# A change to a kernel

A Trainium2 kernel in Tile for eight cores. Each change is traced through the code before it is run; then its result is given, and at the end why.

## The inputs

From the reference program:

~~~python
kernel_name = 'mk_seq_preln_d1_jaxref_r8_d914cf'
_drawn_inputs = setup_float32
def setup_float32(seed: int=0):
    np.random.seed(seed)
    _w = jnp.asarray
    def _L0_attn_setup():
        import jax, jax.numpy as jnp
        import numpy as np
        N_HEADS = 16
        HEAD_DIM = 64
        DIM = 128
        BATCH = 2
        SEQ = 256
        key = jax.random.key(0)
        ks = jax.random.split(key, 6)
        hd = N_HEADS * HEAD_DIM
        scale_in = 1.0 / np.sqrt(DIM)
        scale_out = 1.0 / np.sqrt(hd)
        return {'x': jax.random.normal(ks[0], (BATCH, SEQ, DIM), dtype=jnp.float32), 'Wq': jax.random.normal(ks[1], (DIM, hd), dtype=jnp.float32) * scale_in, 'Wk': jax.random.normal(ks[2], (DIM, hd), dtype=jnp.float32) * scale_in, 'Wv': jax.random.normal(ks[3], (DIM, hd), dtype=jnp.float32) * scale_in, 'Wo': jax.random.normal(ks[4], (hd, DIM), dtype=jnp.float32) * scale_out, 'bo': jnp.zeros((DIM,), dtype=jnp.float32)}
    _L0_attn_in = _L0_attn_setup()
    def _L0_ffn_setup():
        import jax, jax.numpy as jnp
        import numpy as np
        NUM_EXPERTS = 160
        TOP_K = 8
        ROUTED_SCALE = 2.5
        HIDDEN = 128
        INTER = 64
        key = jax.random.key(0)
        ks = jax.random.split(key, 7)
        B, S = (1, 256)
        return {'hidden_states': jax.random.normal(ks[0], (B, S, HIDDEN), dtype=jnp.float32), 'router_w': jax.random.normal(ks[1], (NUM_EXPERTS, HIDDEN), dtype=jnp.float32) * 0.02, 'expert_bias': jnp.zeros((NUM_EXPERTS,), dtype=jnp.float32), 'w_gate': jax.random.normal(ks[2], (NUM_EXPERTS, INTER, HIDDEN), dtype=jnp.float32) * 0.02, 'w_down': jax.random.normal(ks[3], (NUM_EXPERTS, HIDDEN, INTER), dtype=jnp.float32) * 0.02, 'w_gate_shared': jax.random.normal(ks[4], (INTER, HIDDEN), dtype=jnp.float32) * 0.02, 'w_down_shared': jax.random.normal(ks[5], (HIDDEN, INTER), dtype=jnp.float32) * 0.02}
    _L0_ffn_in = _L0_ffn_setup()
    _d = {'L0_attn_x': _L0_attn_in['x'], 'L0_attn_Wq': _L0_attn_in['Wq'], 'L0_attn_Wk': _L0_attn_in['Wk'], 'L0_attn_Wv': _L0_attn_in['Wv'], 'L0_attn_Wo': _L0_attn_in['Wo'], 'L0_attn_bo': _L0_attn_in['bo'], 'L0_ffn_router_w': _L0_ffn_in['router_w'], 'L0_ffn_expert_bias': _L0_ffn_in['expert_bias'], 'L0_ffn_w_gate': _L0_ffn_in['w_gate'], 'L0_ffn_w_down': _L0_ffn_in['w_down'], 'L0_ffn_w_gate_shared': _L0_ffn_in['w_gate_shared'], 'L0_ffn_w_down_shared': _L0_ffn_in['w_down_shared']}
    _x0 = _d['L0_attn_x']
    _d['L0_attn_x'] = jax.random.normal(jax.random.fold_in(jax.random.key(0), 1), (16, 256, 128), dtype=_x0.dtype)
    del _x0
    return _d
def setup_float32(seed=0):
    import zlib
    import numpy as np
    out = dict(_drawn_inputs(seed))
    spreads = {'L0_attn_bo': (0.0, 0.1), 'L0_ffn_expert_bias': (0.0, 0.578)}
    factors = {'L0_ffn_router_w': 3.685,
     'L0_ffn_w_gate': 3.522,
     'L0_ffn_w_down': 3.508,
     'L0_ffn_w_gate_shared': 3.117,
     'L0_ffn_w_down_shared': 3.07}
    for name, (base, spread) in spreads.items():
        noise = np.random.default_rng([zlib.crc32(name.encode()), seed]).standard_normal(out[name].shape)
        drawn = base * np.exp(spread * noise) if base else spread * noise
        out[name] = jnp.asarray(drawn.astype(out[name].dtype))
    for name, factor in factors.items():
        out[name] = (out[name] * factor).astype(out[name].dtype)
    return out
def setup_inputs():
    return {k: jnp.asarray(v).astype(jnp.bfloat16) for k, v in setup_float32(0).items()}
~~~

## The kernel

This version passes the check below.

~~~python
import re
import concourse.bass as bass
from concourse import mybir
from concourse.masks import make_identity
BF = mybir.dt.bfloat16
F32 = mybir.dt.float32
ACTF = mybir.ActivationFunctionType
ALU = mybir.AluOpType
AX = mybir.AxisListType
ORDER = """
Ln1 xT0 Lo1 xTc0 k02 q03 k02e k00 Lm1 v01 q03e v11 k00e v01e wg1 v11e q01 wg1e q00 q01e k01 q00e v10 k01e wd0 k03 v10e wd0e A1 A5 k03e E1
xT1 wg0 xTc1 q02 wg0e E5 q13 k10 A7 k10e q13e sw A0 E7 swc q12 k13 q12e E0 v00 A3 k13e v21 q02e A4 v00e E3 k12 v21e wd1 B1 k12e A2 E4 B5
wd1e B0 Na1 Na5 B3 E2 Nb1 A10 Na0 Nb5 v31 Na3 Nb0 E10 B4 Nb3 A15 Na4 B2 Nb4 v31e q10 Na2 A6 E15 Nb2 q11 q10e T0 E6 q11e B10 k11 T0e A12 A11
k11e E12 B15 O0 Na10 Na15 Nb10 E11 v20 Nb15 A13 X0 v30 La0 E13 B7 B11 v30e A9 v20e A14 Na11 Na7 B6 Nb11 E9 Lb0 B13 Nb7 B12 Na13 E14 Na6 R0
Na12 A8 Nb13 Nb6 B9 E8 Rc0 Nb12 T1 Na9 Nb9 S10 L0 G0 Ss0 T1e B8 Lg0 G1 Na8 Ka0 O1 Th0 Nb8 Pb0 B14 gt0 X1 U0 S20 T2 Kb0 gs0 C0 U1 Sx0 G2 Na14
C0e U2 G3 FLa Nb14 U3 G4 La1 T3 T2e U4 G5 T3e O2 U5 Lb1 O3 M0 G6 X2 X3 R1 G7 La2 U6 D0 Rc1 M1 U7 FLb L1 S11 G8 FLc Lg1 D1 M2 Ss1 Th1 G9 U8
Ka1 D2 M3 Pb1 S21 G10 U9 Kb1 D3 Sx1 M4 U10 C1 G11 Lb2 C1e D4 M5 gt1 U11 G12 gs1 R2 D5 U12 M6 G13 Rc2 M7 D6 U13 S12 La3 G14 Ss2 L2 M8 D7 U14
G15 Lg2 M9 Th2 D8 Pb2 Lb3 U15 G16 Ka2 R3 D9 M10 U16 G17 Kb2 F0 D10 gt2 Rc3 U17 M11 G18 gs2 S13 C2 U18 D11 C2e M12 G19 Ss3 L3 G20 M13 U19 D12
Lg3 M14 U20 S23 S22 G21 Ka3 D13 Th3 U21 Sx3 D14 Sx2 M15 G22 gt3 Pb3 M16 G23 U22 D15 gs3 D16 U23 M17 G24 Kb3 D17 M18 U24 G25 M19 C3 D18 U25
M20 G26 C3e D19 M21 U26 G27 F1 M22 D20 U27 G28 M23 D21 U28 G29 M24 D22 U29 D23 M25 G30 M26 G31 U30 D24 D25 U31 M27 G32 M28 D26 U32 G33 M29
D27 U33 G34 M30 D28 U34 D29 M31 D30 F2 M32 G35 G36 M33 U35 D31 D32 U36 M34 G37 M35 D33 U37 G38 M36 D34 U38 G39 M37 D35 U39 D36 M38 D37 M39
D38 D39 F3
"""
ENG = dict(p.split(":") for p in """
q00e:A k00e:D q01e:D k01e:D q02e:A k02e:A q03e:A k03e:D v00e:D v01e:A v10e:D v11e:D q10e:D k10e:D q11e:D k11e:D q12e:D k12e:D q13e:A k13e:D
v20e:A v21e:D v30e:D v31e:A wg0e:D wd0e:A wg1e:A wd1e:D T0e:D C0e:D T1e:D C1e:D T2e:D C2e:D T3e:D C3e:A
""".split())
SHIFT = 40.0
MESH = ("core_a", "core_b", "hbm")
def input_shard_spec():
    return {
        "L0_attn_x": (MESH, None, None),
        "L0_ffn_w_gate": (MESH, None, None),
        "L0_ffn_w_down": (MESH, None, None),
    }
def kernel(tc, ins, outs):
    nc = tc.nc
    x_in = ins["L0_attn_x"]
    out = outs[0]
    NT, NB, H, D, E, NP = 4, 2, 16, 64, 160, 8
    groups = [list(range(8))]
    from contextlib import ExitStack
    ctx = ExitStack()
    with ctx:
        const = ctx.enter_context(tc.tile_pool(name="const", bufs=1))
        work = ctx.enter_context(tc.tile_pool(name="work", bufs=2))
        pexp = ctx.enter_context(tc.tile_pool(name="pexp", bufs=5))
        cbp = ctx.enter_context(tc.tile_pool(name="cbp", bufs=12))
        moe = ctx.enter_context(tc.tile_pool(name="moe", bufs=3))
        dram = ctx.enter_context(tc.tile_pool(name="dram", bufs=1, space=bass.MemoryType.DRAM))
        ps2 = ctx.enter_context(tc.tile_pool(name="ps2", bufs=2, space=bass.MemoryType.PSUM))
        ps1 = ctx.enter_context(tc.tile_pool(name="ps1", bufs=4, space=bass.MemoryType.PSUM))
        eps = const.tile([128, 1], F32, name="eps")
        sq = const.tile([128, 1], F32, name="sq")
        nc.vector.memset(eps[:], 1e-5)
        nc.scalar.activation(sq[:], eps[:], ACTF.Sqrt)
        x_sb = const.tile([128, NT, 128], BF, name="x_sb")
        nc.sync.dma_start(out=x_sb[:, 0:2, :].rearrange("p t d -> p (t d)"), in_=x_in[0, :, :].rearrange("(p t) d -> p (t d)", t=2))
        nc.scalar.dma_start(out=x_sb[:, 2:4, :], in_=x_in[1, :, :].rearrange("(t p) d -> p t d", t=2))
        wq = const.tile([128, 1024], BF, name="wq")
        wk = const.tile([128, 1024], BF, name="wk")
        wv = const.tile([128, 1024], BF, name="wv")
        nc.scalar.dma_start(out=wq[:], in_=ins["L0_attn_Wq"][:, :])
        nc.sync.dma_start(out=wk[:], in_=ins["L0_attn_Wk"][:, :])
        nc.scalar.dma_start(out=wv[:], in_=ins["L0_attn_Wv"][:, :])
        wg_n = const.tile([128, 10, 128], BF, name="wg_n")
        nc.sync.dma_start(out=wg_n[:], in_=ins["L0_ffn_w_gate"][:, :, :].rearrange("e i h -> (e i) h").rearrange("(p f) h -> p f h", f=10))
        wd_n = const.tile([128, 20, 64], BF, name="wd_n")
        nc.sync.dma_start(out=wd_n[:], in_=ins["L0_ffn_w_down"][:, :, :].rearrange("e h i -> h e i"))
        bo_b = const.tile([128, 128], BF, name="bo_b")
        nc.sync.dma_start(out=bo_b[:], in_=ins["L0_attn_bo"][:].partition_broadcast(128))
        rw_a = const.tile([128, 128], BF, name="rw_a")
        rw_b = const.tile([128, 128], BF, name="rw_b")
        nc.sync.dma_start(out=rw_a[:], in_=ins["L0_ffn_router_w"][0:128, :])
        nc.gpsimd.memset(rw_b[:], 0.0)
        nc.sync.dma_start(out=rw_b[0:32, :], in_=ins["L0_ffn_router_w"][128:160, :])
        wo = const.tile([128, 8, 128], BF, name="wo")
        nc.sync.dma_start(out=wo[:], in_=ins["L0_attn_Wo"][:, :].rearrange("(k p) d -> p k d", p=128))
        wgs = const.tile([128, 128], BF, name="wgs")
        wds = const.tile([128, 128], BF, name="wds")
        nc.gpsimd.memset(wgs[64:128, :], 0.0)
        nc.gpsimd.memset(wds[:, 64:128], 0.0)
        nc.sync.dma_start(out=wgs[0:64, :], in_=ins["L0_ffn_w_gate_shared"][:, :])
        nc.sync.dma_start(out=wds[:, 0:64], in_=ins["L0_ffn_w_down_shared"][:, :])
        eb_b = const.tile([128, E], BF, name="eb_b")
        nc.sync.dma_start(out=eb_b[:], in_=ins["L0_ffn_expert_bias"][:].partition_broadcast(128))
        ident = const.tile([128, 128], BF, name="ident")
        make_identity(nc, ident[:])
        mhalf = const.tile([128, NT], F32, name="mhalf")
        warm = const.tile([128, 512], BF, name="warm")
        va = [[const.tile([128, 8, 65], BF, name=f"va{t}{h}") for h in range(2)] for t in range(NT)]
        xn = const.tile([128, NT, 128], BF, name="xn")
        xnT = [const.tile([128, 256], BF, name=f"xnT{b}") for b in range(NB)]
        wmine = [const.tile([128, 10, 128], BF, name=f"wmine{h}") for h in range(2)]
        wallg = const.tile([128, 8, 1280], BF, name="wallg")
        walld = const.tile([128, 8, 1280], BF, name="walld")
        qT = [[const.tile([128, 2, 256], BF, name=f"qT{b}{h}") for h in range(4)] for b in range(NB)]
        kT = [[const.tile([128, 2, 256], BF, name=f"kT{b}{h}") for h in range(4)] for b in range(NB)]
        xb = [const.tile([128, 128], F32, name=f"xb{g}") for g in range(NT)]
        smallT = const.tile([128, 4, 128], BF, name="smallT")
        x1 = [const.tile([128, 128], F32, name=f"x1{g}") for g in range(NT)]
        gs = [const.tile([128, 1], F32, name=f"gs{g}") for g in range(NT)]
        x2T = [const.tile([128, 128], BF, name=f"x2T{g}") for g in range(NT)]
        rcs = const.tile([128, NT, H], F32, name="rcs")
        ob = [const.tile([128, 2, 128], BF, name=f"ob{b}") for b in range(NB)]
        oall = [const.tile([128, 8, 256], BF, name="oall0")] + [const.tile([64, 8, 2, 128], BF, name=f"oall{i}") for i in (1, 2)]
        cw0 = const.tile([128, 208], BF, name="cw0")
        nc.gpsimd.memset(cw0[:, 160:208], 0.0)
        cdr = [dram.tile([E, 128], BF, name=f"cdr{g}") for g in range(1, NT)]
        cbq = []
        ones = const.tile([128, 128], BF, name="ones")
        good = const.tile([128, 2], BF, name="good")
        goods = const.tile([128, 8, 2], BF, name="goods")
        flag = const.tile([1, 1], mybir.dt.int32, name="flag")
        DQ = [nc.sync]
        st = {}
        def ln_stats(src, n, root=False):
            stt = work.tile([128, n, 6], F32, name="ln_st", tag="ln_st")
            for i in range(n):
                nc.vector.bn_stats(out=stt[:, i, :], in_=src[:, i, :])
            return ln_rest(stt, n, root)
        def ln_rest(stt, n, root=False):
            mv = work.tile([128, n, 2], F32, name="ln_mv", tag="ln_mv")
            for i in range(n):
                nc.vector.bn_aggr(out=mv[:, i, :], in_=stt[:, i, :])
            if root:
                sd = work.tile([128, n], F32, name="ln_sd", tag="ln_sd")
                nc.scalar.activation(sd[:], mv[:, :, 1], ACTF.Sqrt, bias=eps[:])
                return mv, sd
            ve = work.tile([128, n], F32, name="ln_ve", tag="ln_ve")
            nc.vector.tensor_scalar_add(ve[:], mv[:, :, 1], 1e-5)
            rs = work.tile([128, n], F32, name="ln_rs", tag="ln_rs")
            nc.gpsimd.tensor_tensor(out=rs[:], in0=ve[:], in1=mhalf[:, 0:n], op=ALU.pow)
            return mv, rs
        def ln_apply(src, dst, n, mv, rs, eng=nc.vector):
            for i in range(n):
                eng.tensor_scalar(
                    out=dst[:, i, :],
                    in0=src[:, i, :],
                    scalar1=mv[:, i, 0:1],
                    scalar2=rs[:, i : i + 1],
                    op0=ALU.subtract,
                    op1=ALU.mult,
                )
        def evac(n, dst, src):
            if ENG[n] == "A":
                nc.scalar.copy(dst, src)
            else:
                nc.vector.tensor_copy(dst, src)
        def Ln(b):
            stt = st["ln1"] = work.tile([128, 2, 6], F32, name="ln_st", tag="ln_st")
            for i in range(2):
                nc.vector.bn_stats(out=stt[:, i, :], in_=x_sb[:, 2 + i, :])
        def Lo(b):
            st["ln1"] = ln_rest(st["ln1"], 2)
            for i in range(NT):
                nc.gpsimd.tensor_tensor(out=xb[i][:], in0=x_sb[:, i, :], in1=bo_b[:], op=ALU.add)
        def Lm(b):
            ln_apply(x_sb[:, 2:4, :], xn[:, 2:4, :], 2, *st.pop("ln1"))
        def xT(b):
            pt = st["xT", b] = ps1.tile([128, 256], BF, name="pt", tag="one")
            for i in range(2):
                nc.tensor.transpose(pt[:, i * 128 : (i + 1) * 128], xn[:, 2 * b + i, :], ident[:])
        def xTc(b):
            nc.vector.tensor_copy(xnT[b][:], st.pop(("xT", b))[:])
        def q(b, u, w=wq, key="q"):
            ps = st[key, b, u] = ps1.tile([128, 2, 256], F32, name="qk", tag="one")
            for j in range(2):
                p = 2 * u + j
                nc.tensor.matmul(ps[:, j, :], lhsT=w[:, p * 128 : (p + 1) * 128], rhs=xnT[b][:], start=True, stop=True)
        def k(b, u):
            q(b, u, wk, "k")
        def qe(b, u):
            evac(f"q{b}{u}e", qT[b][u][:], st.pop(("q", b, u))[:])
        def ke(b, u):
            evac(f"k{b}{u}e", kT[b][u][:], st.pop(("k", b, u))[:])
        def v(t, h):
            ps = st["v", t, h] = ps1.tile([128, 512], F32, name="vv", tag="one")
            tt = t % 2 * 128
            nc.tensor.matmul(ps[:], lhsT=xnT[t // 2][:, tt : tt + 128], rhs=wv[:, h * 512 : (h + 1) * 512], start=True, stop=True)
        def ve(t, h):
            evac(f"v{t}{h}e", va[t][h][:, :, 0:64], st.pop(("v", t, h))[:].rearrange("p (h d) -> p h d", d=64))
        def wg(h):
            pw = st["wg", h] = ps1.tile([128, 5, 128], BF, name="pw", tag="one")
            for i in range(5):
                nc.tensor.transpose(pw[:, i, :], wg_n[:, 5 * h + i, :], ident[:])
        def wd(h):
            pw = st["wd", h] = ps1.tile([128, 5, 128], BF, name="pw", tag="one")
            for i in range(5):
                t = 5 * h + i
                nc.tensor.transpose(pw[:, i, :], wd_n[:, 2 * t : 2 * t + 2, :].rearrange("p a i -> p (a i)"), ident[:])
        def wge(h):
            view = wmine[0][:].rearrange("p k f -> p (k f)").rearrange("p (q f) -> p f q", f=10)
            evac(f"wg{h}e", view[:, 5 * h : 5 * h + 5, :], st.pop(("wg", h))[:])
            gather("g")
        def wde(h):
            evac(f"wd{h}e", wmine[1][:, 5 * h : 5 * h + 5, :], st.pop(("wd", h))[:])
            gather("d")
        def gather(which):
            st["n", which] = st.get(("n", which), 0) + 1
            for i, (w, dst) in enumerate((("g", wallg), ("d", walld))):
                if st.get(("n", w)) == 2 and (w == "g" or st.get(("n", "g")) == 3):
                    st["n", w] = 3
                    with tc.collective(replica_groups=groups, shared_outs=[dst[:]], sems=1) as cc:
                        (recv,) = cc.sems
                        inc = cc.remote_dma_broadcast_einops(
                            dst[:], wmine[i][:].rearrange("p k f -> p (k f)"), remote_sem=recv, repeat="R p f -> S p R f"
                        )
                        cc.wait_inc(recv, inc, acquire=[dst[:]])
        def sw():
            pr = st["sw"] = ps1.tile([128, 4, 128], BF, name="pr", tag="one")
            for i, w in enumerate((rw_a, rw_b, wgs, wds)):
                nc.tensor.transpose(pr[:, i, :], w[:], ident[:])
        def swc():
            pr = st.pop("sw")
            nc.vector.tensor_copy(smallT[:], pr[:])
        def A(n):
            g, u = divmod(n, 4)
            b, it = divmod(g, 2)
            ps = st["A", n] = ps2.tile([128, 2, 512], F32, name="s_ji", tag="two")
            for pp in range(2):
                for jt in range(2):
                    for o in range(2):
                        r = slice(64 * o, 64 * o + 64)
                        c0 = (2 * pp + jt) * 128
                        nc.tensor.matmul(
                            ps[:, o, c0 : c0 + 128],
                            lhsT=kT[b][u][r, pp, jt * 128 : jt * 128 + 128],
                            rhs=qT[b][u][r, pp, it * 128 : it * 128 + 128],
                            start=True,
                            stop=True,
                        )
        def E_(n):
            e = st["E", n] = pexp.tile([128, 2, 512], BF, name="pT", tag="pT")
            nc.scalar.activation(e[:], st.pop(("A", n))[:], ACTF.Exp, scale=0.125, bias=-SHIFT)
        def B(n):
            g, u = divmod(n, 4)
            b, it = divmod(g, 2)
            e = st.pop(("E", n))
            po = st["B", n] = ps1.tile([128, 4, 65], F32, name="po", tag="one")
            for c in range(4):
                pp, o = divmod(c, 2)
                h = 4 * u + c
                for jt in range(2):
                    c0 = (2 * pp + jt) * 128
                    nc.tensor.matmul(
                        po[:, c, :],
                        lhsT=e[:, o, c0 : c0 + 128],
                        rhs=va[2 * b + jt][h // 8][:, h % 8, :],
                        start=(jt == 0),
                        stop=(jt == 1),
                    )
        def Na(n):
            g, u = divmod(n, 4)
            nc.vector.reciprocal(rcs[:, g, 4 * u : 4 * u + 4].unsqueeze(2), st["B", n][:, :, 64:65])
        def Nb(n):
            g, u = divmod(n, 4)
            if ("at", g) not in st:
                st["at", g] = work.tile([128, 1024], BF, name="a_sb", tag="a_sb", bufs=4)
            nc.vector.tensor_tensor(
                out=st["at", g][:, u * 256 : (u + 1) * 256].rearrange("p (c d) -> p c d", d=64),
                in0=st.pop(("B", n))[:, :, 0:64],
                in1=rcs[:, g, 4 * u : 4 * u + 4].unsqueeze(2).to_broadcast([128, 4, 64]),
                op=ALU.mult,
            )
        def T(g):
            pa = st["T", g] = ps1.tile([128, 8, 128], BF, name="pa", tag="one")
            at = st.pop(("at", g))
            for i in range(8):
                nc.tensor.transpose(pa[:, i, :], at[:, i * 128 : (i + 1) * 128], ident[:])
        def Te(g):
            st["aT", g] = work.tile([128, 8, 128], BF, name="aT", tag="aT")
            evac(f"T{g}e", st["aT", g][:], st.pop(("T", g))[:])
        def O(g):
            aT = st.pop(("aT", g))
            pw_ = st["O", g] = ps1.tile([128, 128], F32, name="pwo", tag="one")
            for i in range(8):
                nc.tensor.matmul(pw_[:], lhsT=aT[:, i, :], rhs=wo[:, i, :], start=(i == 0), stop=(i == 7))
        def X(g):
            nc.vector.tensor_tensor(out=x1[g][:], in0=st.pop(("O", g))[:], in1=xb[g][:], op=ALU.add)
        def La(g):
            st["ln", g] = ln_stats(x1[g][:].unsqueeze(1), 1)
        def Lb(g):
            x2 = st["x2", g] = work.tile([128, 1, 128], BF, name="x2", tag="x2")
            ln_apply(x1[g][:].unsqueeze(1), x2, 1, *st.pop(("ln", g)))
        def R(g):
            pt = st["R", g] = ps1.tile([128, 128], BF, name="pt2", tag="one")
            nc.tensor.transpose(pt[:], st.pop(("x2", g))[:, 0, :], ident[:])
        def Rc(g):
            nc.vector.tensor_copy(x2T[g][:], st.pop(("R", g))[:])
        def L(g):
            pl = st["L", g] = ps1.tile([128, E], F32, name="pl", tag="one")
            nc.tensor.matmul(pl[:], lhsT=x2T[g][:], rhs=smallT[:].rearrange("p a f -> p (a f)")[:, 0:E], start=True, stop=True)
        def Lg(g):
            lg = st["lg", g] = work.tile([128, E], F32, name="lg", tag="lg")
            nc.vector.tensor_tensor(out=lg[:], in0=st.pop(("L", g))[:], in1=eb_b[:], op=ALU.add)
        def Th(g):
            th = st["th", g] = work.tile([128, E], F32, name="th", tag="th")
            nc.scalar.activation(th[:], st["lg", g][:], ACTF.Tanh, scale=0.5)
        def Pb(g):
            pb = st["pb", g] = work.tile([128, E], F32, name="pb", tag="pb")
            nc.scalar.activation(pb[:], st.pop(("th", g))[:], ACTF.Copy, scale=0.5, bias=0.5)
        def Ka(g):
            lg = st["lg", g]
            t8 = st["t8", g] = work.tile([128, 8], F32, name="t8", tag="t8")
            nc.vector.max(out=t8[:], in_=lg[:])
            rep = st["rep", g] = work.tile([128, E], F32, name="rep", tag="rep")
            nc.vector.match_replace(out=rep[:], in_to_replace=t8[:], in_values=lg[:], imm_value=-3.0e38)
        def Kb(g):
            rep, pb = st.pop(("rep", g)), st.pop(("pb", g))
            cw = st["cw", g] = cw0 if g == 0 else work.tile([128, E], BF, name="cw", tag="cw")
            if g == 0:
                view = cw[:, 0:160].rearrange("p (k q a) -> p a q k", a=2, q=10)
            else:
                view = cw[:].rearrange("p (q a k) -> p a q k", a=2, q=10)
            for a in range(2):
                nc.vector.scalar_tensor_tensor(
                    out=view[:, a, :, :],
                    in0=rep[:].rearrange("p (q k a) -> p q k a", k=8, a=2)[:, :, :, a],
                    scalar=-2.9e38,
                    in1=pb[:].rearrange("p (q k a) -> p q k a", k=8, a=2)[:, :, :, a],
                    op0=ALU.is_lt,
                    op1=ALU.mult,
                )
        def gt(g):
            t = st["gt", g] = work.tile([128, 8], F32, name="gtt", tag="gtt")
            nc.scalar.activation(t[:], st["t8", g][:], ACTF.Tanh, scale=0.5)
        def gs_(g):
            t = st.pop(("gt", g))
            nc.vector.tensor_scalar(out=t[:], in0=t[:], scalar1=0.5, scalar2=0.5, op0=ALU.mult, op1=ALU.add)
            nc.vector.tensor_reduce(out=gs[g][:], in_=t[:], op=ALU.add, axis=AX.X)
            nc.vector.tensor_scalar(out=gs[g][:], in0=gs[g][:], scalar1=1e-9, scalar2=0.4, op0=ALU.add, op1=ALU.mult)
            nc.vector.reciprocal(gs[g][:], gs[g][:])
        def C(g):
            cw = st.pop(("cw", g))
            if g == 0:
                pc = st["C", g] = ps1.tile([68, 8, 128], BF, name="pc", tag="one")
                for i in range(8):
                    nc.tensor.transpose(pc[:, i, :], cw[:, 20 * i : 20 * i + 68], ident[:])
            else:
                pc = st["C", g] = ps1.tile([80, 2, 128], BF, name="pc", tag="one")
                for i in range(2):
                    nc.tensor.transpose(pc[:, i, :], cw[:, 80 * i : 80 * i + 80], ident[:])
        def Ce(g):
            pc = st.pop(("C", g))
            if g == 0:
                crow = work.tile([20, 8, 128], BF, name="crow", tag="crow", bufs=1)
                evac(f"C{g}e", crow[:], pc[0:20, :, :])
                st["crow", g] = crow[:].rearrange("(q a) k t -> q a (k t)", a=2)
            else:
                c80 = work.tile([80, 2, 128], BF, name="c80", tag="c80")
                evac(f"C{g}e", c80[:], pc[:])
                DQ[-1].dma_start(out=cdr[g - 1][:].rearrange("(h r) t -> r h t", h=2), in_=c80[:])
                st["crow", g] = cdr[g - 1][:].rearrange("(q a k) t -> q a (k t)", a=2, k=8)
            spread()
        def spread():
            while len(cbq) < 40 and ("crow", len(cbq) // 10) in st and len(cbq) - pos["m"] < 12:
                crow, qq = st["crow", len(cbq) // 10], len(cbq) % 10
                cbt = cbp.tile([128, 8, 128], BF, name="cbt", tag="cbt")
                src = crow[qq].unsqueeze(1).to_broadcast([2, 64, 1024])
                DQ[-1].dma_start(out=cbt[:].rearrange("p k t -> p (k t)"), in_=src)
                cbq.append(cbt)
        def S1(g):
            z = st["S1", g] = ps1.tile([128, 128], F32, name="zs", tag="one")
            nc.tensor.matmul(z[:], lhsT=smallT[:, 2, :], rhs=x2T[g][:], start=True, stop=True)
        def Ss(g):
            s = st["ss", g] = moe.tile([128, 128], BF, name="ss", tag="ss", bufs=2)
            nc.scalar.activation(s[:], st.pop(("S1", g))[:], ACTF.Silu)
        def S2(g):
            ph = st["S2", g] = ps1.tile([128, 128], F32, name="ph", tag="one")
            nc.tensor.matmul(ph[:], lhsT=st.pop(("ss", g))[:], rhs=smallT[:, 3, :], start=True, stop=True)
        def Sx(g):
            nc.vector.tensor_tensor(out=x1[g][:], in0=st.pop(("S2", g))[:], in1=x1[g][:], op=ALU.add)
        def G(i):
            g, c = divmod(i, 10)
            z = st["z", i] = ps2.tile([128, 8, 128], F32, name="z", tag="two")
            for j in range(8):
                r, kk = divmod(8 * c + j, 10)
                nc.tensor.matmul(z[:, j, :], lhsT=wallg[:, r, kk * 128 : (kk + 1) * 128], rhs=x2T[g][:], start=True, stop=True)
        def U(i):
            s = st["s", i] = moe.tile([128, 8, 128], BF, name="s", tag="s", bufs=12)
            nc.scalar.activation(s[:], st.pop(("z", i))[:], ACTF.Silu)
        def M(i):
            hw = st["hw", i] = moe.tile([128, 8, 128], BF, name="hw", tag="hw")
            nc.vector.tensor_tensor(out=hw[:], in0=st.pop(("s", i))[:], in1=cbq[i][:], op=ALU.mult)
            pos["m"] = i + 1
            spread()
        def D_(i):
            g, c = divmod(i, 10)
            if c == 0:
                st["acc", g] = ps1.tile([128, 128], F32, name="acc", tag="one")
            hw = st.pop(("hw", i))
            for j in range(8):
                r, kk = divmod(8 * c + j, 10)
                nc.tensor.matmul(
                    st["acc", g][:],
                    lhsT=hw[:, j, :],
                    rhs=walld[:, r, kk * 128 : (kk + 1) * 128],
                    start=(c == 0 and j == 0),
                    stop=(c == 9 and j == 7),
                )
        def F(g):
            b, it = divmod(g, 2)
            nc.vector.scalar_tensor_tensor(
                out=ob[b][:, it, :], in0=st.pop(("acc", g))[:], scalar=gs[g][:], in1=x1[g][:], op0=ALU.mult, op1=ALU.add
            )
            if g == 0:
                return
            if g == 1:
                src, dst, pat = ob[0][:].rearrange("p a f -> p (a f)"), oall[0], "R p f -> S p R f"
                to = out[:, :, :].rearrange("(r b) (p t) d -> b p r (t d)", b=2, t=2)[0]
            else:
                src, dst, pat = ob[1][:, it, :], oall[g - 1], "R (p t) f -> S p R t f"
                to = out[:, :, :].rearrange("(r b) (i p t) d -> b i p r (t d)", b=2, i=2, t=2)[1, it]
            frm = dst[:] if g == 1 else dst[:].rearrange("p r t f -> p r (t f)")
            with tc.collective(replica_groups=groups, shared_outs=[dst[:]], sems=1) as cc:
                (recv,) = cc.sems
                inc = cc.remote_dma_broadcast_einops(dst[:], src, remote_sem=recv, repeat=pat, **({} if g == 1 else {"sizes": {"t": 2}}))
                cc.wait_inc(recv, inc, acquire=[dst[:]])
            (DQ[-1] if g == 3 else nc.gpsimd).dma_start(out=to, in_=frm)
        def FLa():
            mm = work.tile([128, 2], F32, name="mm", tag="mm")
            flat = rcs[:].rearrange("p g h -> p (g h)")
            nc.vector.tensor_reduce(out=mm[:, 0:1], in_=flat, op=ALU.max, axis=AX.X)
            nc.vector.tensor_reduce(out=mm[:, 1:2], in_=flat, op=ALU.min, axis=AX.X)
            nc.vector.tensor_scalar(out=mm[:, 0:1], in0=mm[:, 0:1], scalar1=2.0**90, scalar2=None, op0=ALU.is_le)
            nc.vector.scalar_tensor_tensor(
                out=good[:, 0:1], in0=mm[:, 1:2], scalar=2.0**-100, in1=mm[:, 0:1], op0=ALU.is_ge, op1=ALU.mult
            )
            with tc.collective(replica_groups=groups, shared_outs=[goods[:]], sems=1) as cc:
                (recv,) = cc.sems
                inc = cc.remote_dma_broadcast_einops(goods[:], good[:], remote_sem=recv, repeat="R p f -> S p R f")
                cc.wait_inc(recv, inc, acquire=[goods[:]])
        def FLb():
            pf = st["FL"] = ps1.tile([128, 16], F32, name="pf", tag="one")
            nc.tensor.matmul(pf[:], lhsT=ones[:], rhs=goods[:].rearrange("p r f -> p (r f)"), start=True, stop=True)
        def FLc():
            cnt = work.tile([1, 1], F32, name="cnt", tag="cnt")
            nc.vector.tensor_reduce(out=cnt[:], in_=st.pop("FL")[0:1, :], op=ALU.add, axis=AX.X)
            nc.vector.tensor_scalar(out=flag[:], in0=cnt[:], scalar1=1023.5, scalar2=None, op0=ALU.is_lt)
        def safe_attention(g):
            b, it = divmod(g, 2)
            at = st["at", g] = work.tile([128, 1024], BF, name="a_sb", tag="a_sb", bufs=4)
            for p in range(8):
                ps = ps2.tile([128, 2, 512], F32, name="s_ij", tag="two")
                for o in range(2):
                    r = slice(64 * o, 64 * o + 64)
                    nc.tensor.matmul(
                        ps[:, o, 0:256],
                        lhsT=qT[b][p // 2][r, p % 2, it * 128 : it * 128 + 128],
                        rhs=kT[b][p // 2][r, p % 2, :],
                        start=True,
                        stop=True,
                    )
                mx = work.tile([128, 2], F32, name="mx", tag="mx")
                nc.vector.tensor_reduce(out=mx[:], in_=ps[:, :, 0:256], op=ALU.max, axis=AX.X)
                nc.vector.tensor_scalar_mul(mx[:], mx[:], -0.125)
                e = pexp.tile([128, 2, 512], BF, name="pT", tag="pT")
                for o in range(2):
                    nc.scalar.activation(e[:, o, 0:256], ps[:, o, 0:256], ACTF.Exp, scale=0.125, bias=mx[:, o : o + 1])
                pe = ps1.tile([128, 4, 128], BF, name="pe", tag="one")
                for o in range(2):
                    for jt in range(2):
                        nc.tensor.transpose(pe[:, 2 * o + jt, :], e[:, o, jt * 128 : jt * 128 + 128], ident[:])
                eT = pexp.tile([128, 2, 512], BF, name="pT", tag="pT")
                nc.vector.tensor_copy(eT[:, 0, :], pe[:].rearrange("p a t -> p (a t)"))
                po = ps1.tile([128, 2, 65], F32, name="po", tag="one")
                for o in range(2):
                    h = 2 * p + o
                    for jt in range(2):
                        c0 = (2 * o + jt) * 128
                        nc.tensor.matmul(
                            po[:, o, :],
                            lhsT=eT[:, 0, c0 : c0 + 128],
                            rhs=va[2 * b + jt][h // 8][:, h % 8, :],
                            start=(jt == 0),
                            stop=(jt == 1),
                        )
                rc = work.tile([128, 2, 1], F32, name="rc", tag="rc")
                nc.vector.reciprocal(rc[:], po[:, :, 64:65])
                nc.vector.tensor_tensor(
                    out=at[:, p * 128 : (p + 1) * 128].rearrange("p (c d) -> p c d", d=64),
                    in0=po[:, :, 0:64],
                    in1=rc[:].to_broadcast([128, 2, 64]),
                    op=ALU.mult,
                )
        def redo():
            for key in [kk for kk in st if isinstance(kk, tuple) and kk[0] == "crow"]:
                st.pop(key)
            cbq.clear()
            DQ.append(nc.gpsimd)
            pos["m"] = 0
            for g in range(NT):
                safe_attention(g)
                for name in "T Te O X La Lb R Rc L Lg Th Pb Ka Kb C Ce S1 Ss S2 Sx gt gs".split():
                    stage[name](g)
                for i in range(10 * g, 10 * g + 10):
                    for name in "GUMD":
                        stage[name](i)
                F(g)
        pos = {"m": 0}
        stage = {
            "xT": xT, "xTc": xTc, "q": q, "k": k, "v": v, "qe": qe, "ke": ke, "ve": ve, "wg": wg, "wd": wd, "wge": wge, "wde": wde,
            "sw": sw, "swc": swc, "A": A, "E": E_, "B": B, "Na": Na, "Nb": Nb, "T": T, "Te": Te, "O": O, "X": X, "La": La, "Lb": Lb, "R": R,
            "Rc": Rc, "L": L, "Lg": Lg, "Th": Th, "Pb": Pb, "Ka": Ka, "Kb": Kb, "gt": gt, "gs": gs_, "C": C, "Ce": Ce, "S1": S1,
            "Ss": Ss, "S2": S2, "Sx": Sx, "G": G, "U": U, "M": M, "D": D_, "F": F,
        }
        stage |= {"Ln": Ln, "Lo": Lo, "Lm": Lm, "FLa": FLa, "FLb": FLb, "FLc": FLc}
        def run(name):
            m = re.fullmatch(r"(S[12]|[A-Za-z]+)(\d*)(e?)", name)
            fn, num, tail = m.groups()
            args = [int(c) for c in num] if fn in ("q", "k", "v") else [int(num)] if num else []
            stage[fn + tail](*args)
        EN = mybir.EngineType
        with tc.manual_schedule(engines={EN.PE, EN.Activation, EN.DVE}):
            V, S = nc.vector.tensor_copy, nc.scalar.copy
            nc.vector.memset(mhalf[:], -0.5)
            nc.vector.memset(ones[:], 1.0)
            nc.vector.memset(good[:], 0.0)
            nc.vector.memset(warm[:], 0.0)
            for t in range(NT):
                for h in range(2):
                    nc.vector.memset(va[t][h][:, :, 64:65], 1.0)
            pwarm = ps2.tile([128, 2, 512], F32, name="pwarm", tag="two")
            for i in range(7):
                nc.tensor.matmul(pwarm[:, 0, :], lhsT=warm[:, 0:128], rhs=warm[:], start=True, stop=True)
            mv, sd = ln_stats(x_sb[:, 0:2, :], 2, root=True)
            nc.scalar.activation(sq[:], eps[:], ACTF.Exp)
            nc.vector.reciprocal(sd[:], sd[:])
            ln_apply(x_sb[:, 0:2, :], xn[:, 0:2, :], 2, mv, sd)
            for name in ORDER.split():
                run(name)
            bad = nc.values_load(flag[0:1, 0:1], min_val=0, max_val=1)
            with tc.If(bad > 0):
                redo()
~~~

## The check

Each version is built for the chip and then run in the instruction-level simulator with its race detector on. The run must end, and the outputs must be finite and agree with the reference within bounds. A version can fail by a data race, a semaphore race, a deadlock, NaN or inf, wrong values, a read of memory that it has not written, or a refusal by the build. The simulator fills memory that was never written with NaN and refuses most reads of bytes that still belong to an earlier tile. Tile gives a tile its slot at its first write; tiles of one tag take their slots in the order in which the code first writes them, while other ready work may be reordered; a deadlock over slots is found when the kernel is built. The race detector takes semaphore waits and drains, with what follows from them, as order. Queue order serves between TensorE's matmuls and transposes, except in the row-tile case below; on another engine it does not order a compute instruction's write after an earlier compute instruction's read, whatever the distance. It also counts as data races, when nothing orders them, two engines on one PSUM bank and 32-partition quadrant, reads included; two matmuls from different row tiles of one tiling mode into one bank and quadrant; and two Pool instructions in which different Q7 cores both read or both write the same 16 partitions, the cores being counted from each operand's start partition. A wait on an engine's compute instruction covers its earlier compute instructions. Most reads of SBUF or PSUM bytes last written under another tensor's name are refused, padding included.

## Change 1, to the kernel above

~~~diff
--- before.py
+++ after.py
@@ -8,22 +8,22 @@
 ALU = mybir.AluOpType
 AX = mybir.AxisListType
 ORDER = """
-Ln1 xT0 Lo1 xTc0 k02 q03 k02e k00 Lm1 v01 q03e v11 k00e v01e wg1 v11e q01 wg1e q00 q01e k01 q00e v10 k01e wd0 k03 v10e wd0e A1 A5 k03e E1
-xT1 wg0 xTc1 q02 wg0e E5 q13 k10 A7 k10e q13e sw A0 E7 swc q12 k13 q12e E0 v00 A3 k13e v21 q02e A4 v00e E3 k12 v21e wd1 B1 k12e A2 E4 B5
-wd1e B0 Na1 Na5 B3 E2 Nb1 A10 Na0 Nb5 v31 Na3 Nb0 E10 B4 Nb3 A15 Na4 B2 Nb4 v31e q10 Na2 A6 E15 Nb2 q11 q10e T0 E6 q11e B10 k11 T0e A12 A11
-k11e E12 B15 O0 Na10 Na15 Nb10 E11 v20 Nb15 A13 X0 v30 La0 E13 B7 B11 v30e A9 v20e A14 Na11 Na7 B6 Nb11 E9 Lb0 B13 Nb7 B12 Na13 E14 Na6 R0
-Na12 A8 Nb13 Nb6 B9 E8 Rc0 Nb12 T1 Na9 Nb9 S10 L0 G0 Ss0 T1e B8 Lg0 G1 Na8 Ka0 O1 Th0 Nb8 Pb0 B14 gt0 X1 U0 S20 T2 Kb0 gs0 C0 U1 Sx0 G2 Na14
-C0e U2 G3 FLa Nb14 U3 G4 La1 T3 T2e U4 G5 T3e O2 U5 Lb1 O3 M0 G6 X2 X3 R1 G7 La2 U6 D0 Rc1 M1 U7 FLb L1 S11 G8 FLc Lg1 D1 M2 Ss1 Th1 G9 U8
-Ka1 D2 M3 Pb1 S21 G10 U9 Kb1 D3 Sx1 M4 U10 C1 G11 Lb2 C1e D4 M5 gt1 U11 G12 gs1 R2 D5 U12 M6 G13 Rc2 M7 D6 U13 S12 La3 G14 Ss2 L2 M8 D7 U14
-G15 Lg2 M9 Th2 D8 Pb2 Lb3 U15 G16 Ka2 R3 D9 M10 U16 G17 Kb2 F0 D10 gt2 Rc3 U17 M11 G18 gs2 S13 C2 U18 D11 C2e M12 G19 Ss3 L3 G20 M13 U19 D12
-Lg3 M14 U20 S23 S22 G21 Ka3 D13 Th3 U21 Sx3 D14 Sx2 M15 G22 gt3 Pb3 M16 G23 U22 D15 gs3 D16 U23 M17 G24 Kb3 D17 M18 U24 G25 M19 C3 D18 U25
-M20 G26 C3e D19 M21 U26 G27 F1 M22 D20 U27 G28 M23 D21 U28 G29 M24 D22 U29 D23 M25 G30 M26 G31 U30 D24 D25 U31 M27 G32 M28 D26 U32 G33 M29
-D27 U33 G34 M30 D28 U34 D29 M31 D30 F2 M32 G35 G36 M33 U35 D31 D32 U36 M34 G37 M35 D33 U37 G38 M36 D34 U38 G39 M37 D35 U39 D36 M38 D37 M39
-D38 D39 F3
+Ln1 xT0 xTc0 Lo1 q01 q03 q01e k01 q03e k02 k01e k03 Lm1 q00 k03e k00 q00e A1 k00e A3 k02e xT1 E1 v11 xTc1 v10 v11e v01 v10e v00 A0 v01e E3
+q12 v00e q02 wg0 q12e q02e q13 E0 wg1 wg0e B3 A4 wg1e Na3 q13e A2 k11 E2 Nb3 wd1 k11e B1 wd0 E4 Na1 A6 wd1e B2 wd0e E6 q11 Nb1 B0 Na2 v20
+Nb2 A7 q11e Na0 v20e A5 E7 k13 Nb0 k10 k13e k12 E5 T0 k12e v31 A11 k10e T0e A14 E11 B4 v31e v21 q10 Na4 E14 Nb4 O0 q10e B5 A10 v21e X0 Na5
+A12 La0 E10 sw B7 Nb5 B6 Na7 E12 B11 swc A9 Lb0 Na11 Na6 Nb7 E9 A15 Nb11 R0 B10 Rc0 B14 E15 Nb6 L0 A8 Na10 Na14 Lg0 v30 Nb10 E8 T1 Ka0 A13
+T1e Th0 G0 Pb0 E13 Kb0 O1 v30e C0 U0 X1 Nb14 B12 C0e B9 B8 G1 Na12 Na9 Nb12 B13 Na8 Nb9 B15 U1 Nb8 G2 Na13 Na15 Nb13 T2 U2 Nb15 S10 G3 La1
+Ss0 T3 T2e U3 G4 Lb1 O2 T3e U4 R1 G5 Rc1 M0 L1 S11 G6 U5 X2 Lg1 D0 M1 U6 S20 G7 M2 O3 Th1 La2 U7 G8 Ka1 D1 Pb1 U8 X3 G9 Kb1 Lb2 D2 M3 U9 G10
+Sx0 M4 C1 D3 gt0 C1e La3 U10 G11 D4 M5 U11 G12 M6 D5 U12 Lb3 R2 M7 G13 D6 gs0 U13 R3 G14 M8 D7 FLa U14 G15 Rc3 Rc2 D8 M9 U15 L2 L3 G16 Lg2
+Lg3 Th2 D9 M10 Ss1 U16 G17 M11 D10 Pb2 Ka2 U17 S13 G18 Kb2 D11 gt2 M12 Th3 G19 U18 F0 C2 M13 D12 Pb3 C2e G20 M14 S21 S12 D13 U20 M15 D14 M16
+U19 D15 G21 M17 gt1 Ss2 D16 U21 M18 G22 M19 D17 Ss3 U22 G23 Ka3 D18 U23 Kb3 G24 M20 FLb C3 D19 U24 C3e G25 M21 gt3 D20 U25 M22 G26 D21 M23
+U26 G27 FLc Sx1 D22 M24 U27 G28 M25 D23 U28 gs2 G29 D24 M26 U29 G30 gs1 D25 U30 M27 G31 M28 D26 U31 G32 M29 D27 U32 D28 G33 G34 U33 M30 D29
+D30 M31 U34 G35 M32 D31 U35 G36 M33 D32 U36 M34 G37 F1 D33 M35 U37 G38 gs3 D34 U38 M36 G39 D35 M37 U39 D36 M38 S22 D37 M39 D38 Sx2 S23 D39
+Sx3 F2 F3
 """
 ENG = dict(p.split(":") for p in """
-q00e:A k00e:D q01e:D k01e:D q02e:A k02e:A q03e:A k03e:D v00e:D v01e:A v10e:D v11e:D q10e:D k10e:D q11e:D k11e:D q12e:D k12e:D q13e:A k13e:D
-v20e:A v21e:D v30e:D v31e:A wg0e:D wd0e:A wg1e:A wd1e:D T0e:D C0e:D T1e:D C1e:D T2e:D C2e:D T3e:D C3e:A
+q00e:D k00e:A q01e:A k01e:A q02e:D k02e:D q03e:D k03e:A v00e:D v01e:D v10e:A v11e:D q10e:D k10e:A q11e:A k11e:D q12e:A k12e:D q13e:D k13e:D
+v20e:D v21e:A v30e:D v31e:D wg0e:D wd0e:D wg1e:A wd1e:D T0e:D C0e:D T1e:D C1e:A T2e:D C2e:A T3e:D C3e:D
 """.split())
 SHIFT = 40.0
 MESH = ("core_a", "core_b", "hbm")
@@ -43,7 +43,7 @@
     ctx = ExitStack()
     with ctx:
         const = ctx.enter_context(tc.tile_pool(name="const", bufs=1))
-        work = ctx.enter_context(tc.tile_pool(name="work", bufs=2))
+        work = ctx.enter_context(tc.tile_pool(name="work", bufs=4))
         pexp = ctx.enter_context(tc.tile_pool(name="pexp", bufs=5))
         cbp = ctx.enter_context(tc.tile_pool(name="cbp", bufs=12))
         moe = ctx.enter_context(tc.tile_pool(name="moe", bufs=3))
@@ -153,8 +153,6 @@
                 nc.vector.bn_stats(out=stt[:, i, :], in_=x_sb[:, 2 + i, :])
         def Lo(b):
             st["ln1"] = ln_rest(st["ln1"], 2)
-            for i in range(NT):
-                nc.gpsimd.tensor_tensor(out=xb[i][:], in0=x_sb[:, i, :], in1=bo_b[:], op=ALU.add)
         def Lm(b):
             ln_apply(x_sb[:, 2:4, :], xn[:, 2:4, :], 2, *st.pop("ln1"))
         def xT(b):
@@ -269,6 +267,10 @@
             for i in range(8):
                 nc.tensor.transpose(pa[:, i, :], at[:, i * 128 : (i + 1) * 128], ident[:])
         def Te(g):
+            if "xb" not in st:
+                st["xb"] = True
+                for i in range(NT):
+                    nc.gpsimd.tensor_tensor(out=xb[i][:], in0=x_sb[:, i, :], in1=bo_b[:], op=ALU.add)
             st["aT", g] = work.tile([128, 8, 128], BF, name="aT", tag="aT")
             evac(f"T{g}e", st["aT", g][:], st.pop(("T", g))[:])
         def O(g):
@@ -512,7 +514,7 @@
             args = [int(c) for c in num] if fn in ("q", "k", "v") else [int(num)] if num else []
             stage[fn + tail](*args)
         EN = mybir.EngineType
-        with tc.manual_schedule(engines={EN.PE, EN.Activation, EN.DVE}):
+        with tc.manual_schedule(engines={EN.PE, EN.Activation, EN.DVE, EN.Pool}):
             V, S = nc.vector.tensor_copy, nc.scalar.copy
             nc.vector.memset(mhalf[:], -0.5)
             nc.vector.memset(ones[:], 1.0)
~~~

### Trace

1. Hunks in order.
- `ORDER`: the issue order of every stage. It touches PSUM tags "one" (4 slots) and "two" (2 slots), and SBUF tags pT (5), hw (3), s (12), cbt (12) and those of `work`.
- `ENG`: evacuations move between ScalarE and VectorE.
- `work`: `bufs` goes from 2 to 4.
- `Lo`: loses the four Pool adds into `xb`. `Te` gains them, guarded by `"xb" not in st`.
- `manual_schedule`: `EN.Pool` joins, so Pool also issues in code order.

2. Space. Does `work` at 4 fit? Per-partition bytes, padded to 32:
- One set of default-depth tags: ln_st 64; mv, sd, ve, rs 128; aT 2048; x2 256; lg, th, pb, rep 2560; cw 320; c80 512; t8, gtt, mm, cnt, mx, rc 192. This sums to 6080.
- Four sets are 24320. With a_sb 8192 and crow 2048, `work` is 34560.
- `const`, from `eps` to `warm`: 64+1024+6144+2560+2560+256+512+2048+512+320+256+32+1024 = 17312.
- Then va 8448, xn and xnT 2048, wmine 5120, walls 40960, qT and kT 16384, xb 2048, smallT 1024, x1 2048, gs 128, x2T 1024, rcs 256, ob 1024, oall 12288, cw0 416, ones 256 and the flags 96. The `const` total is 110880.
- pexp 10240, cbp 24576, moe 512+24576+6144 = 31232.

The sum is 211488. The Trainium skill's SBUF page gives about 208 KiB usable after the descriptor scratch, which is about 212,800. It fits with about 1,300 bytes left, which is narrow.

3. Are five tiles of tag "one" ever live? A tile lives from its PE write to its evacuation.
- First trips: `xT0 xTc0` 1 then 0; q01, q03 2; k01 after q01e 2; k02 after q03e 2. `k03 Lm1 q00` gives k02, k03, q00 = 3. `k03e k00` 3, q00e and k00e leave 1.
- `wg1 wg0e B3`: q13, wg1, B3 = 3. `q11 Nb1 B0 Na2 v20`: B2, q11, B0, v20 = 4, then `Nb2` frees one.
- `sw B7 Nb5 B6 ... B11`: sw, B7, B6, B11 = 4, then `swc`.
- Middle: S11 stays until `Ss1`. `D0`, `S20`, `O3` give S11, acc0, S20, O3 = 4, then `X3`. `R2` and `R3` beside S11 and acc0 make 4, then `Rc3 Rc2`. `L2 L3` make 4, then `Lg2 Lg3`.
- D10 opens acc1 before F0: after `Ss1` the set is acc0, acc1, and S13 makes 3. F0 drops it to 2, C2 makes 3, C2e 2; `S21 S12` make 4 with acc1 and S13, then `Ss2` and `Ss3`.
- `FLb C3`: acc1, S21, FLb, C3 = 4. C3e, then D20 opens acc2: 4 again. FLc and Sx1 leave acc1, acc2.
- D30 makes 3, F1 leaves 2, S22 makes 3. Last: `Sx2 S23 D39 Sx3 F2 F3` peaks at 3.

The maximum is 4, so no write waits for a later evacuation.

4. Tag "two".
- pwarm's last access is PE's own, before A1. `A1 A3 E1 A0 E3 E0` never holds more than 2. `A4 A2 E2`, `A11 A14 E11` and `A13 G0 E13` are all 2.
- `G5 G6 U5 U6 G7` is 2. `G18 G19 U18 G20 U20 U19 G21` is 2, with U20 ahead of U19. M16 precedes U19, and M19 follows it, so each key exists when popped.
- `G33 G34 U33 U34 G35` is 2.

This closes.

5. SBUF rings.
- pT: E7, E5, E11 over E4 and E6 make 5; B4 frees one before E14 makes 5; B5 before E10; B7 and B6 before E12. At E13 the set is 12, 9, 15, 8, 13 = 5. Then B12.
- hw: M17, M18, M19 are live before D17 = 3; M23, M24, M25 before D23 = 3; M27, M28, M29 before D27 = 3.
- s never exceeds 5. cbt is capped by `len(cbq) - pos["m"] < 12`.
- Does `cbq[i]` exist at M? C0e precedes M0, C1e comes at `pos` 5 and C2e at 14, both before M10 and M20; C3e comes at 21, before M30.
- t8 and gtt stretch because gt1 and gs1 are late, but four groups fit four slots. ss: S21 reads ss1 before Ss2 writes, so two are live.

6. Does each stage find its operands?
- A1 needs q01e and k01e, which precede it. A3 needs q03e and k03e, present. A0 follows q00e and k00e. A2 follows q02e and k02e.
- B3 reads `va[0][1]` and `va[1][1]`: v01e and v11e are earlier. B1 reads half 0: v10e and v00e are earlier. B11 follows v31e and v21e; B12 follows v20e and v30e.
- T0 has Nb3, Nb1, Nb2, Nb0 before it. T1 has Nb4, 5, 7, 6. T2 has Nb11, 10, 9, 8. T3 has Nb14, 12, 13, 15.
- L0 follows Rc0 and swc. Kb0 follows Pb0 and Ka0. FLa follows all sixteen Na stages, so `rcs` is full.
- Each F follows its gs and Sx: gs0 and Sx0 precede F0; gs1, Sx1 precede F1; gs2, gs3, Sx2, Sx3 precede F2 and F3. FLc writes `flag` before `values_load`.
- Names are complete: 8 each of q, k, v and 16 each of A, E, B, Na, Nb.

7. `xb` moved. Is it written before X reads it? `T0e` runs the adds, and `O1`, `X0` come later; X0 reads `xb[0]` under that name. `x_sb` and `bo_b` are DMA-loaded and tracked. In `redo` the key "xb" stays in `st`, because only `crow` keys are popped, and the tile remains valid. GpSimd operands are all SBUF, which is legal.

8. Pool in code order. Could it stall for ever? After the opening memsets the Pool stream holds Lo1's pow, then any Pool part of the two gathers, the xb adds, the La pows, FLa and the F stages. Both gathers have their sources (`wg0e wg1e wd1e wd0e`) before T0e, and those evacuations depend on no later Pool result. If Pool holds a receive wait there, every core has its send earlier in the same order, so the waits end. La3 precedes FLa; F1, F2 and F3 need only DVE results. The stream has no backward edge.

9. `ENG` changes. All moved evacuations are PSUM reads by ScalarE or VectorE into bf16 SBUF, legal for both per the Trainium skill's PSUM page. Every key that `evac` uses is present. Cross-engine order on the banks comes from the tile tracking. The gather order is kept: the second wge fires "g", then the second wde finds `("n","g") == 3` and fires "d".

10. Weighing. Nothing found fails. The riskiest places are the space (about 1,300 bytes spare) and the four full "one" slots at D20, closed by `C3e` before it and `FLc` after it. A pass is forecast, with the doubt resting on the space margin and on Pool's fixed order round the collectives.

Verdict before the run: it passes the check (chance of passing: 77 in 100).

### Result

The version passed the check.

## Why change 1 passed

A near version deadlocked:

~~~text
concourse.bass_interp.DeadlockException: Deadlock detected!
Tile gtt_1591 (needed by I-1592, InstActivation from kernel.py::327) is waiting for a slot of tag 'gtt' (without tag= or offset=, a tile's tag is its name) of pool 'work' (bufs=2); all of that tag's slots are held by gtt_1364, gtt_1478.
Tile z_1631 (needed by I-1632, InstMatmult from kernel.py::379) is waiting for a slot of tag 'two' of pool 'ps2' (bufs=2); all of that tag's slots are held by z_1578, z_1608.
[cut]
~~~

From that version to this one:

~~~diff
--- before.py
+++ after.py
@@ -44,5 +44,5 @@
     with ctx:
         const = ctx.enter_context(tc.tile_pool(name="const", bufs=1))
-        work = ctx.enter_context(tc.tile_pool(name="work", bufs=2))
+        work = ctx.enter_context(tc.tile_pool(name="work", bufs=4))
         pexp = ctx.enter_context(tc.tile_pool(name="pexp", bufs=5))
         cbp = ctx.enter_context(tc.tile_pool(name="cbp", bufs=12))
@@ -154,6 +154,4 @@
         def Lo(b):
             st["ln1"] = ln_rest(st["ln1"], 2)
-            for i in range(NT):
-                nc.gpsimd.tensor_tensor(out=xb[i][:], in0=x_sb[:, i, :], in1=bo_b[:], op=ALU.add)
         def Lm(b):
             ln_apply(x_sb[:, 2:4, :], xn[:, 2:4, :], 2, *st.pop("ln1"))
@@ -270,4 +268,8 @@
                 nc.tensor.transpose(pa[:, i, :], at[:, i * 128 : (i + 1) * 128], ident[:])
         def Te(g):
+            if "xb" not in st:
+                st["xb"] = True
+                for i in range(NT):
+                    nc.gpsimd.tensor_tensor(out=xb[i][:], in0=x_sb[:, i, :], in1=bo_b[:], op=ALU.add)
             st["aT", g] = work.tile([128, 8, 128], BF, name="aT", tag="aT")
             evac(f"T{g}e", st["aT", g][:], st.pop(("T", g))[:])
@@ -513,5 +515,5 @@
             stage[fn + tail](*args)
         EN = mybir.EngineType
-        with tc.manual_schedule(engines={EN.PE, EN.Activation, EN.DVE}):
+        with tc.manual_schedule(engines={EN.PE, EN.Activation, EN.DVE, EN.Pool}):
             V, S = nc.vector.tensor_copy, nc.scalar.copy
             nc.vector.memset(mhalf[:], -0.5)
~~~

It could most easily have broken at the tag `gtt`. `gt` writes a `gtt` tile on ScalarE and `gs_` reads it last on VectorE. The new `ORDER` reads `gt2 ... gt1 ... gt3 ... gs2 ... gs1`, with `gs0` already past, so three tiles are live when `gt3` writes.

The line that keeps it right is `work = ctx.enter_context(tc.tile_pool(name="work", bufs=4))`.

At `bufs=2` a cycle closes. `gt3` on ScalarE waits for a slot that only `gs2` or the later `gs1` frees. Both stand after `M25` on VectorE. `M25` needs `U25`, which is queued behind `gt3` on ScalarE. All of these engines are under `manual_schedule`, so nothing can be reordered around it.

The message names this: `gtt_1591`, for an `InstActivation`, waits while `gtt_1364` and `gtt_1478` hold all slots with `bufs=2`. By the order these are likely gt3, gt2 and gt1. `z_1631` on tag `two` is a consequence: likely G27, with G25 and G26 unread because `U25` never runs.

The shown difference includes only this depth, the move of the `xb` adds and `EN.Pool`. The rule, a slot is freed only after its tile's last access, comes from the message and the code.

On a chip. No chip run of this version is shown, and a pass in the simulator leaves that open.

The trace in hindsight. The forecast was right, and step 5 decided it: "four groups fit four slots". Step 10 ranked the space and tag "one" above it.

- Step 5: "s never exceeds 5" is false. At `U8` only `M0` to `M2` have run, so tiles 3 to 8 are live: 6 of 12.
- Step 8: "F1, F2 and F3 need only DVE results" is false. F1 and F2 issue `nc.gpsimd.dma_start(out=to, in_=frm)`, which reads the received `dst` and so needs the peers' sends too.
- Step 8's "If Pool holds a receive wait there" is a guess: `cc.wait_inc` holds no engine by default; those DMAs wait for the receive.

The sums of step 2 (211488, about 1,300 spare) and the four-slot peaks of step 3 recount correctly. The result settles the doubts on space and Pool order.

To carry over. When stages are reordered under a manual schedule, count for each pool tag how many tiles are live at once, including small tags such as `gtt`, and check whether the reader that would free a slot is itself queued behind the blocked write.
